# A change to a kernel

A Trainium2 kernel in raw Bass. Each change is traced through the code before it is run; then its result is given, and at the end why.

## The inputs

From the reference program:

~~~python
kernel_name = 'mk_conv_preact_d2_conv_nchw512_r2_ba38c7'
~~~

The reference program's inputs, by name, type and shape:

~~~text
x: float32 [4, 256, 32, 32]
L0_conv_ln_w: float32 [256]
L0_conv_ln_b: float32 [256]
L0_conv_q_w: float32 [256, 256]
L0_conv_k_w: float32 [256, 256]
L0_conv_v_w: float32 [256, 256]
L0_conv_o_w: float32 [256, 256]
L0_conv_W1: float32 [8, 32, 32]
L0_conv_b1: float32 [8, 1, 32]
L0_conv_ttt_ln_w: float32 [8, 32]
L0_conv_ttt_ln_b: float32 [8, 32]
L0_conv_lr_w: float32 [8, 1, 256]
L0_conv_lr_b: float32 [8, 1, 1]
L0_conv_tok_idx_delta: float32 [16]
L0_conv_post_w: float32 [256]
L0_conv_post_b: float32 [256]
L1_conv_W: float32 [256, 281]
L1_conv_bias: float32 [256]
~~~

## The kernel

This version passes the check below. Parts that the changes do not touch are left out, as marked.

~~~python
from contextlib import ExitStack
import numpy as np
import concourse.bass as bass
from concourse import mybir
F32 = mybir.dt.float32
ALU = mybir.AluOpType
ACT = mybir.ActivationFunctionType
AX = mybir.AxisListType
ds = bass.ds
P = 128
B, C, H, W_ = 4, 256, 32, 32
N = H * W_
NT = B * N
J = C // P
NH, HD, CS = 8, 32, 16
NC = N // CS
E = 2
BLK = 512
NBLK = NT // BLK
PER = N // BLK
GROUP = 8
KS = 5
S = KS * KS
PAD = KS // 2
RB = 4
NRB = H // RB
# ... lines 27 to 33 stand in the diff
def columns(widths):
    at, out = 0, {}
    for name, w in widths.items():
        out[name] = (at, w)
        at += w
# ... lines 39 to 41 left out
def build(nc, x, out, wq, wk, wv, wo, wlr, wx, ws, params, consts, rope):
    ctx = ExitStack()
    with ctx:
        def sb(name, shape):
            return ctx.enter_context(nc.sbuf_tensor(name, shape, F32))
        def sem(name):
            return ctx.enter_context(nc.semaphore(name))
        X = sb("X", [P, J, NT])
        KP = sb("KP", [P, J, NT])
        QP = sb("QP", [P, J, NT])
        KN = sb("KN", [P, J, NT])
        TT = sb("TT", [P, J, NT])
        par = sb("par", [P, NPARAM])
# ... lines 55 to 61 stand in the diff
        used = [0]
        def scol(n):
            used[0] += n
            assert used[0] <= 512
            return small[:, used[0] - n:used[0]]
# ... lines 67 to 73 stand in the diff
        b0 = scol(HD)
        stat = scol(J * B * 2 * 6)
        mv = scol(J * B * 2)
# ... lines 77 to 83 stand in the diff
                return v
            r = eng.alloc_register(f"count{len(counts)}")
            counts.append(r)
            eng.reg_mov(r, v)
            return eng.snap(r, min_val=1, max_val=1 << 12)
        class Carve:
            def __init__(self):
                self.at = 0
            def __call__(self, *dims):
# ... lines 93 to 97 left out
                    return v
                names = "abcdef"[:len(dims)]
                return v.rearrange(f"p ({' '.join(names)}) -> p {' '.join(names)}",
                                   **dict(zip(names, dims)))
# ... lines 102 to 107 stand in the diff
            return cst[0:rows, at + i:at + i + n]
        ident, mean_c, mean_g = ccol("ident"), ccol("mean_c"), ccol("mean_g")
        def group_norm(block, src, tag, extra_vector=None, extra_loads=None):
            s_bn, s_mv, s_g1, s_gc, s_dev, s_g2, s_var, s_sd, s_r, s_a = (
                sem(f"{tag}_{n}") for n in ("bn", "mv", "g1", "gc", "dev", "g2", "var", "sd", "r", "a"))
            s_in = [sem(f"{tag}_in{b}") for b in range(B)]
            s_par = sem(f"{tag}_par")
# ... lines 115 to 120 left out
            def _(dve):
                for b in range(B):
                    for j in range(J):
# ... lines 124 to 126 left out
                        for h in range(PER):
                            nc.vector.bn_stats(
                                st[:, PER * k + h, :],
                                src[:, j, b * N + h * BLK:b * N + (h + 1) * BLK]).then_inc(s_bn, 1)
# ... lines 131 to 135 left out
                nc.vector.tensor_copy(gm, PS[:, 0, 0:2 * B * J]).then_inc(s_gc, 1)
                dve.wait_ge(s_gc, 1)
                dve.wait_ge(s_mv, B * J)
                m2 = mv.rearrange("p (k t) -> p k t", t=2)
                g2 = gm.rearrange("p (k t) -> p k t", t=2)
                nc.vector.tensor_tensor(gdev, m2[:, :, 0], g2[:, :, 0], ALU.subtract).then_inc(s_dev, 1)
# ... lines 142 to 167 left out
        s_k0 = sem("s_k0")
# ... lines 169 to 174 left out
        with nc.Block() as block:
            s_d = sem("derive")
            def derive(dve, s_par):
# ... lines 178 to 183 left out
                nc.vector.tensor_scalar(neg_g, pcol("g", 0, E), -1.0, None, ALU.mult).then_inc(s_d, 1)
                nc.vector.tensor_tensor(bbg, pcol("bb", 0, E), pcol("g", 0, E), ALU.mult).then_inc(s_d, 1)
# ... lines 186 to 188 left out
                link(nc.vector.tensor_tensor(tok, ccol("inv_t"), pcol("delta", 0, CS), ALU.add))
# ... lines 190 to 195 left out
                link(nc.vector.tensor_scalar(upd_mask, ccol("emask"), tok[:, CS - 1:CS], -1.0,
                                             ALU.mult, ALU.mult))
                link(nc.vector.tensor_scalar(ones_blk[:, :], ccol("chunk_ones"), tok[:, CS - 1:CS], -1.0,
                                             ALU.mult, ALU.mult))
# ... lines 200 to 205 left out
                link(nc.vector.scalar_tensor_tensor(
                    b0, gdev[:, J:J + 1].broadcast_to([P, HD]), -1.0 / HD, pcol("b1_row", 0, HD),
                    ALU.mult, ALU.add))
            @block.gpsimd
# ... lines 210 to 216 stand in the diff
        sq = carve(J, BLK)
        sd = carve(BLK)
        kc, ksw = carve(2, BLK), carve(2, BLK)
        wkv = carve(J, 2 * C)
# ... lines 221 to 225 left out
        def layer_norm(tag, src, sq, sd, eps, w, b, scale):
            q = {n: sem(f"{tag}_{n}") for n in ("in", "mean", "xc", "sq", "var", "sd", "rs", "xh", "xn")}
# ... lines 228 to 244 left out
            def act_square(act, i, first):
                if not first:
                    act.wait_ge(q["var"], i + 0)
                for j in range(J):
                    act.wait_ge(s_k0, 2)
                    act.wait_ge(q["xc"], i * J + j + 1)
                    nc.scalar.activation(sq[:, j, :], tile(i, j), ACT.Square).then_inc(q["sq"], 1)
# ... lines 252 to 268 left out
                    nc.vector.tensor_tensor(tile(i, j), tile(i, j), sd, ALU.mult).then_inc(q["xh"], 1)
            def act_affine(act, i):
                for j in range(J):
                    act.wait_ge(s_k0, 2)
                    act.wait_ge(q["xh"], i * J + j + 1)
                    nc.scalar.activation(tile(i, j), tile(i, j), ACT.Identity, scale=pcol(w, j),
                                         bias=pcol(b, j)).then_inc(q["xn"], 1)
# ... lines 276 to 285 left out
        with nc.Block() as block:
# ... lines 287 to 344 left out
                def body(i, first, last):
                    pe.wait_ge(q1["xn"], i * J + J)
                    if not last:
                        pe_mean(pe, i + 1, False)
                    for m in range(3):
                        proj(i, m, first)
                    if not last:
                        pe_var(pe, i + 1, False)
                    for m in range(3, NPJ):
                        proj(i, m, first)
# ... lines 355 to 377 left out
                def body(i, first, last):
                    if not last:
                        dve_center(dve, i + 1)
                    for m in range(2):
                        rope_in(i, m, first)
                    if not last:
                        dve_scale(dve, i + 1)
                    for m in range(2, 2 * J):
                        rope_in(i, m, first)
                    if not first:
                        finish_target(i - 1)
# ... lines 389 to 398 left out
            def _(pool):
                def rope_out(i, m):
# ... lines 401 to 403 left out
                    done = value(pool, i * (2 * J) + (m + 1))
# ... lines 405 to 409 left out
                    nc.gpsimd.tensor_tensor(dst, ksw[:, t, :], kc[:, t, :], ALU.add).then_inc(s_rope, 1)
# ... lines 411 to 415 left out
            def _(act):
                def v_out(i, j):
                    act.wait_ge(s_proj, i * NPJ + 2 * J + j + 1)
                    nc.scalar.activation(TT[:, j, ds(i * BLK, BLK)], PS[:, 2 + 2 * J + j, :], ACT.Identity,
                                         scale=neg_g[:, j:j + 1], bias=bbg[:, j:j + 1]).then_inc(s_tt, 1)
                def lr_out(i):
                    act.wait_ge(s_proj, i * NPJ + NPJ)
                    nc.scalar.activation(X[0:NH, 0, ds(i * BLK, BLK)], PS[0:NH, 2, :], ACT.Identity,
                                         bias=pcol("lr_b", rows=NH)).then_inc(s_lr, 1)
# ... lines 425 to 428 left out
                def body(i, last):
                    if not last:
                        norm(i + 1, False)
                    for j in range(J):
                        v_out(i, j)
                    lr_out(i)
# ... lines 435 to 439 left out
                    act_a(act, i + 2)
                    body(i, False)
                body(NBLK - 2, False)
                body(NBLK - 1, True)
# ... lines 444 to 456 stand in the diff
                        tr = nc.tensor.transpose(PS[:, 0, (s * B + b) * NH:(s * B + b + 1) * NH],
                                                 X[0:NH, 0, b * N + s * P:b * N + (s + 1) * P],
                                                 ident[0:NH, 0:NH])
                tr.then_inc(s_tr, 1)
                pe.wait_ge(s_cp, 1)
                for n in range(8):
                    if n >= 2:
                        pe.wait_ge(s_mask, n - 1)
# ... lines 465 to 472 stand in the diff
                    dve.wait_ge(s_spread, n + 1)
                    if n:
                        dve.wait_ge(s_lrh, n)
                    nc.vector.tensor_tensor(
                        lrm.rearrange("p (k h) -> p k h", h=NH),
                        PS[:, 1 + n % 2, 0:256].rearrange("p (k h) -> p k h", h=NH),
                        ccol("headmask").unsqueeze(1).broadcast_to([P, 8 * B, NH]), ALU.mult).then_inc(s_mask, 1)
                    dve.wait_ge(s_mask, n + 1)
                    nc.vector.tensor_reduce(
                        lrh.rearrange("p (s n) b -> p s n b", n=8)[:, :, n, :],
                        lrm.rearrange("p (s b h) -> p s b h", b=B, h=NH), AX.X, ALU.add).then_inc(s_lrh, 1)
            @block.sync
            def _(sp):
                sp.wait_ge(s_tr, 1)
                for k in range(J):
                    for a2 in range(2):
                        for e in range(E):
                            a = 2 * k + a2
                            r = 2 * HD * a2 + HD * e
                            sp.dma_start(X[HD * a:HD * a + HD, e, :], QP[r:r + HD, k, :]).then_inc(s_qperm, 16)
# ... lines 493 to 564 stand in the diff
                            for e in range(E):
                                o = 2 * HD * a2 + HD * e
                                for b in range(B):
                                    nc.tensor.matmul(PS[o:o + HD, WB + k, b * HD:b * HD + HD],
                                                     KHX[p][HD * a:HD * a + HD, e, b, :],
                                                     GL[p][HD * a:HD * a + HD, b, :],
# ... lines 571 to 749 stand in the diff
                def out_store(c):
                    act.wait_ge(q["zt"], c + 1)
# ... lines 752 to 785 stand in the diff
                sp.wait_ge(s_qperm, 16 * 2 * J * E)
        carve = Carve()
        sq, sd = carve(J, BLK), carve(BLK)
        with nc.Block() as block:
            s_pre, s_wo, s_o, s_x1 = (sem(n) for n in ("pre", "wo", "o", "x1"))
            s_xr = [sem(f"xr{b}") for b in range(B)]
            def add_bias(act, i, j):
                act.wait_ge(s_pre, i * J + j + 1)
                return nc.scalar.activation(blk_of(TT[:, j, :], i), blk_of(TT[:, j, :], i), ACT.Identity,
                                            bias=pcol("bb", j))
            q2, ot, act_a, pe_mean, dve_center, act_square, pe_var, act_sd, dve_scale, act_affine = \
# ... lines 797 to 803 left out
            def _(pe):
                pe.wait_ge(s_wo, 16)
                def body(i, first, last):
                    pe.wait_ge(q2["xn"], i * J + J)
                    if not last:
                        pe_mean(pe, i + 1, False)
                    for m in range(J):
                        if m == J - 1 and not last:
                            pe_var(pe, i + 1, False)
                        if not first:
                            pe.wait_ge(s_x1, (i - 1) * J + m + 1)
                        for j in range(J):
                            mm = nc.tensor.matmul(PS[:, 2 + m, :], wsm[:, j, m * P:(m + 1) * P], ot(i, j),
                                                  start=(j == 0), stop=(j == J - 1))
                        mm.then_inc(s_o, 1)
# ... lines 819 to 867 left out
        NXP = J * XW * W_
        XP = [flat(KP)[:, s * NXP:(s + 1) * NXP].rearrange("p (j r x) -> p j r x", j=J, x=W_)
# ... lines 870 to 875 left out
        carve = Carve()
        DST, SRC = [], [G.rearrange("p (r w) -> p r w", w=RW * XW)]
        at = [flat(QP), NG]
        for k, (r, w, _, kept) in enumerate(STAGES):
# ... lines 880 to 896 left out
        with nc.Block() as block:
# ... lines 898 to 984 left out
                def body(b, first):
                    for k, (r, w, sh, kept) in enumerate(STAGES):
                        dve.wait_ge(s_tmp, b * NS + k + 1)
                        nc.vector.scalar_tensor_tensor(DST[k], SRC[k][:, :, 0:kept], ccol("shift_off", k, 1),
                                                       TMP[k], ALU.mult, ALU.add).then_inc(s_st, 1)
                    dve.wait_ge(s_st, b * NS + NS)
                    D = DST[-1].rearrange("p (a r) w -> p a (r w)", r=KS)
                    nc.vector.tensor_tensor(DSQ, D, D, ALU.mult).then_inc(s_dsq, 1)
                    dve.wait_ge(s_dsq, b + 1)
                    nc.vector.tensor_reduce(nrm, DSQ, AX.X, ALU.add).then_inc(s_dss, 1)
                    dve.wait_ge(s_dsd, b + 1)
                    nc.vector.reciprocal(nrm, nrm).then_inc(s_dr, 1)
                    dve.wait_ge(s_dr, b + 1)
                    if not first:
                        dve.wait_ge(s_dt, b + 0)
                    nc.vector.tensor_tensor(DN, D, nrm.unsqueeze(2).broadcast_to([P, NRB, S]), ALU.mult
                                            ).then_inc(s_dn, 1)
# ... lines 1002 to 1005 left out
            def _(act):
# ... lines 1007 to 1040 left out
                def relu(b, p, first):
                    if not first:
                        act.wait_ge(s_out[p], (b - p) * (CV * 8))
                    for k in range(CV):
                        h, o = divmod(k, J)
                        act.wait_ge(s_conv, b * CV + k + 1)
                        nc.scalar.activation(YB[p][:, k, :], PS[:, 6 + k % 2, :], ACT.Relu,
                                             bias=pcol("conv_b", o)).then_inc(s_relu, 1)
# ... lines 1049 to 1061 left out
                stages(B - 1)
                dt_copy(B - 1, False)
                relu(B - 1, 1, False)
def constants():
    p = np.arange(P)
# ... lines 1067 to 1072 stand in the diff
    c["emask"] = row_e[:, None] == np.arange(E)
    c["emask_k"] = ((p // HD) % E)[:, None] == np.arange(E)
    col_e, col_t = np.divmod(np.arange(E * CS), CS)
    c["causal"] = (row_e[:, None] == col_e) & (row_t[:, None] <= col_t)
    c["headmask"] = (row_head[:, None] == np.arange(NH)) / HD
# ... lines 1078 to 1086 left out
    rope = np.stack([np.tile(np.concatenate([cos, cos]), (P // HD, 1)),
                     np.tile(np.concatenate([-sin, sin]), (P // HD, 1))], 1)
# ... lines 1089 to 1130 left out
~~~

## The check

Each version is built for the chip and then run in the instruction-level simulator with its race detector on. The run must end, and the outputs must be finite and agree with the reference within bounds. A version can fail by a data race, a semaphore race, a deadlock, NaN or inf, wrong values, a read of memory that it has not written, or a refusal by the build. The simulator fills memory that was never written with NaN and refuses most reads of bytes that still belong to an earlier tile.

## Change 1, to the kernel above

~~~diff
--- before.py
+++ after.py
@@ -27,7 +27,7 @@
 RW = RB + 2 * PAD
 XW = W_ + 2 * PAD
 EPS_GN, EPS_LN, EPS_IN, EPS_NORM = 1e-5, 1e-5, 1e-6, 1e-6
-CONST = dict(ident=P, mean_c=P, mean_g=P, chunk_ones=P, emask=E, emask_k=E, causal=E * CS, headmask=NH, inv_t=CS,
+CONST = dict(ident=P, center_h=P, mean_c=P, mean_g=P, chunk_ones=P, emask=E, emask_k=E, causal=E * CS, headmask=NH, inv_t=CS,
              shift_on=7, shift_off=7, spread=8 * P)
 PARAM = dict(ln_w=J, ln_b=J, post_w=J, post_b=J, conv_b=J, g=E, bb=E, g_row=HD, b1_row=HD,
              delta=CS, lr_b=1, w1=J * HD)
@@ -55,7 +55,7 @@
         small = sb("small", [P, 512])
         lrh = sb("lrh", [P, NC, B])
         wsm = sb("wsm", [P, J, C])
-        work = sb("work", [P, 6720])
+        work = sb("work", [P, 7424])
         def pcol(name, i=0, n=1, rows=P):
             at = PARAM_AT[name][0] + i
             return par[0:rows, at:at + n]
@@ -67,7 +67,8 @@
         gn_a, gn_c = scol(B * J), scol(B * J)
         eps5, eps6 = scol(1), scol(1)
         neg_g, bbg = scol(E), scol(E)
-        g2row = scol(HD)
+        gpair = scol(2 * HD)
+        g2row = gpair[:, HD:2 * HD]
         amask = scol(E * CS)
         upd_mask = scol(E)
         w0 = scol(J * HD)
@@ -77,7 +78,7 @@
         gm = scol(J * B * 2)
         gdev = scol(J * B)
         tok = scol(CS)
-        neg_mean = scol(B)
+        one = scol(1)
         counts = []
         def value(eng, v):
             if isinstance(v, int):
@@ -102,6 +103,7 @@
         PS = ctx.enter_context(nc.psum_tensor("PS", [P, 8, BLK], F32))
         cst = sb("cst", [P, NCONST])
         ones_blk = sb("ones_blk", [P, P])
+        mask2 = sb("mask2", [P, B * 2 * E * CS])
         def ccol(name, i=0, n=None, rows=P):
             at, w = CONST_AT[name]
             n = w - i if n is None else n
@@ -210,7 +212,8 @@
             def _(pool):
                 pool.memset(eps5, EPS_GN).then_inc(s_k0, 1)
                 pool.memset(eps6, EPS_IN).then_inc(s_k0, 1)
-                pool.memset(neg_mean, -1.0 / HD).then_inc(s_k0, 1)
+                pool.memset(one, 1.0).then_inc(s_k0, 1)
+                pool.memset(gpair[:, 0:HD], 1.0).then_inc(s_k0, 1)
             group_norm(block, X, "gn1", derive, first_loads)
         carve = Carve()
         cosT, sinT = carve(N), carve(N)
@@ -444,13 +447,27 @@
         lrt = work[:, 0:NBLK * B * NH].rearrange("p (s b h) -> p s b h", s=8, b=B)
         lrm = work[:, 256:512]
         with nc.Block() as block:
-            s_sig, s_tr, s_cp, s_spread, s_mask, s_lrh, s_qperm = (
-                sem(n) for n in ("sig", "lr_tr", "lr_cp", "lr_spread", "lr_mask", "lr_h", "qperm"))
+            s_sig, s_tr, s_cp, s_spread, s_mask, s_lrh, s_qperm, s_ct, s_ctc = (
+                sem(n) for n in ("sig", "lr_tr", "lr_cp", "lr_spread", "lr_mask", "lr_h", "qperm", "center",
+                                 "centered"))
+            NCT = 4
             @block.scalar
             def _(act):
                 nc.scalar.activation(X[0:NH, 0, :], X[0:NH, 0, :], ACT.Sigmoid).then_inc(s_sig, 1)
+                for n in range(J * NBLK):
+                    act.wait_ge(s_ct, n + 1)
+                    nc.scalar.activation(TT[:, n % J, (n // J) * BLK:(n // J + 1) * BLK], PS[:, 3 + n % NCT, :],
+                                         ACT.Copy).then_inc(s_ctc, 1)
             @block.tensor
             def _(pe):
+                def center(n):
+                    if n >= NCT:
+                        pe.wait_ge(s_ctc, n - NCT + 1)
+                    nc.tensor.matmul(PS[:, 3 + n % NCT, :], ccol("center_h"),
+                                     TT[:, n % J, (n // J) * BLK:(n // J + 1) * BLK], start=True, stop=True
+                                     ).then_inc(s_ct, 1)
+                for n in range(NCT):
+                    center(n)
                 pe.wait_ge(s_sig, 1)
                 for b in range(B):
                     for s in range(8):
@@ -465,8 +482,16 @@
                     nc.tensor.matmul(PS[:, 1 + n % 2, 0:256], ccol("spread", n * P, P),
                                      lrt.rearrange("p s b h -> p (s b h)"), start=True, stop=True
                                      ).then_inc(s_spread, 1)
+                    if NCT + n < J * NBLK:
+                        center(NCT + n)
+                for n in range(NCT + 8, J * NBLK):
+                    center(n)
             @block.vector
             def _(dve):
+                m4 = mask2.rearrange("p (b s m) -> p b s m", b=B, s=2)
+                nc.vector.tensor_copy(m4[:, :, 0, :], amask.unsqueeze(1).broadcast_to([P, B, E * CS]))
+                nc.vector.tensor_copy(m4[:, :, 1, :].rearrange("p b (e t) -> p b e t", e=E),
+                                      upd_mask.unsqueeze(1).unsqueeze(3).broadcast_to([P, B, E, CS]))
                 dve.wait_ge(s_tr, 1)
                 nc.vector.tensor_copy(lrt.rearrange("p s b h -> p (s b h)"), PS[:, 0, 0:256]).then_inc(s_cp, 1)
                 for n in range(8):
@@ -493,72 +518,83 @@
         carve = Carve()
         KT2 = [carve(J * B, E, CS) for _ in range(2)]
         QT2 = [carve(J * B, E, CS) for _ in range(2)]
-        R = [carve(J, B, HD + CS) for _ in range(2)]
+        R = [carve(J, B, HD + 2 * CS) for _ in range(2)]
         TK = [carve(2, B, E, CS) for _ in range(2)]
         TKH = [carve(2, B, HD) for _ in range(2)]
         KHX = [carve(E, B, HD) for _ in range(2)]
-        AM = [carve(B, E, CS) for _ in range(2)]
+        S1 = [carve(B * 2, CS) for _ in range(2)]
+        AM = [carve(B, 2, E, CS) for _ in range(2)]
         Bs = [carve(B, HD) for _ in range(2)]
-        Z, SQ, XH, GR = (carve(B, HD) for _ in range(4))
+        ZP, XP = carve(2, B, HD), carve(2, B, HD)
+        SQ, Y0, Y1, YL, WX = (carve(B, HD) for _ in range(5))
         GL = [carve(B, HD) for _ in range(2)]
-        Y = carve(2, B, HD)
-        ZQ, SQQ, ZN, ZT = (carve(B, HD) for _ in range(4))
-        ss, sd1, rl, m12 = carve(B), carve(B), carve(B), carve(2, B)
-        sz, mx, mcor = carve(B), carve(B), carve(B)
+        ZQ = [carve(B, HD) for _ in range(2)]
+        SQQ, ZN, ZT = (carve(B, HD) for _ in range(3))
+        sz = carve(2 * B)
+        ss, sd1, rl, m2, m2r = (carve(B) for _ in range(5))
         ssq, sdq = carve(B), carve(B)
         def bc(v, n=HD):
             return v.unsqueeze(2).broadcast_to([P, v.shape[1], n])
-        def grow(v):
-            return v.unsqueeze(1).broadcast_to([P, B, HD])
         WB, BB, ZB, QB = 0, 2, (3, 4), (5, 6)
+        ZW = HD + 2 * CS
         with nc.Block() as block:
-            names = ("init wcopy bcopy kt2 qt2 qr stage tkh khx base qbase am z sq ss sd r xh y1 y yp m w v u "
-                     "rl gl upd attn sz mx mx2 mc mcor zq sqq ssq sdq rq zn zt ot").split()
+            names = ("init wcopy bcopy kt2 qt2 qr kr stage tkh khx base qbase corr s1 am z sq sz zc ss sd r xp "
+                     "y yl yp m mr w rl gl upd attn zq sqq ssq sdq rq zn zt ot").split()
             q = {n: sem(f"scan_{n}") for n in names}
             def chunk(t, c):
                 return t.rearrange("p j (b n) -> p (j b) n", b=B)[:, :, ds(c * CS, CS)]
+            def past(c, n):
+                return c >= n if isinstance(c, int) else n <= 2
+            def run_chunks(eng, body):
+                body(0, 0)
+                body(1, 1)
+                with eng.Fori(1, NC // 2 - 2) as pair:
+                    c = pair * 2
+                    body(c, 0)
+                    body(c + 1, 1)
+                for c in range(NC - 4, NC):
+                    body(c, c % 2)
+            is_last = lambda c: isinstance(c, int) and c == NC - 1
+            near_end = lambda c: isinstance(c, int) and c >= NC - 2
             @block.tensor
             def _(pe):
                 for k in range(J):
                     nc.tensor.matmul(PS[:, WB + k, 0:B * HD].rearrange("p (b d) -> p b d", b=B), ident,
-                                     grow(w0[:, k * HD:(k + 1) * HD]), start=True, stop=True,
-                                     skip_group_check=True)
+                                     w0[:, k * HD:(k + 1) * HD].unsqueeze(1).broadcast_to([P, B, HD]),
+                                     start=True, stop=True, skip_group_check=True)
                 nc.tensor.matmul(PS[:, BB, 0:B * HD].rearrange("p (b d) -> p b d", b=B), ident,
-                                 grow(b0), start=True, stop=True, skip_group_check=True).then_inc(q["init"], 1)
-                def body(c, p, early):
-                    last_but_one, now = value(pe, c - 1), value(pe, c + 1)
+                                 b0.unsqueeze(1).broadcast_to([P, B, HD]), start=True, stop=True,
+                                 skip_group_check=True).then_inc(q["init"], 1)
+                def add_b(bank, width, p):
+                    return nc.tensor.matmul(
+                        PS[:, bank, 0:B * width].rearrange("p (b n) -> p b n", b=B)[:, :, 0:HD], ident, Bs[p],
+                        start=False, stop=False, skip_group_check=True)
+                def base(n, p, ready, state):
                     pe.wait_ge(q["init"], 1)
-                    pe.wait_ge(q["kt2"], now)
-                    pe.wait_ge(q["qr"], c + 1)
-                    pe.wait_ge(q["wcopy"], c + 1)
-                    if not early:
-                        pe.wait_ge(q["am"], last_but_one)
+                    pe.wait_ge(q["kt2"], ready)
+                    pe.wait_ge(q["qr"], ready)
+                    pe.wait_ge(q["kr"], min(n + 1, NC - 1) if isinstance(n, int) else ready)
+                    pe.wait_ge(q["wcopy"], state)
+                    pe.wait_ge(q["bcopy"], state)
                     for b in range(B):
                         for k in range(J):
                             for a2 in range(2):
                                 r, a = 2 * HD * a2, 2 * k + a2
-                                mm = nc.tensor.matmul(
-                                    PS[HD * a:HD * a + HD, ZB[p], b * 48:b * 48 + 48],
+                                nc.tensor.matmul(
+                                    PS[HD * a:HD * a + HD, ZB[p], b * ZW:b * ZW + ZW],
                                     KT2[p][r:r + 64, k * B + b, :, :].rearrange("p e t -> p (e t)"),
-                                    R[p][r:r + 64, k, b, :], start=True, stop=True, skip_group_check=True)
-                    mm.then_inc(q["base"], 1)
-                    pe.wait_ge(q["init"], 1)
-                    pe.wait_ge(q["qt2"], now)
-                    if not early:
-                        pe.wait_ge(q["zq"], last_but_one)
-                    for b in range(B):
-                        for k in range(J):
-                            for a2 in range(2):
-                                r, a = 2 * HD * a2, 2 * k + a2
-                                mm = nc.tensor.matmul(
-                                    PS[HD * a:HD * a + HD, QB[p], b * HD:b * HD + HD],
-                                    QT2[p][r:r + 64, k * B + b, :, :].rearrange("p e t -> p (e t)"),
-                                    R[p][r:r + 64, k, b, 0:HD], start=(b == 0), stop=False,
+                                    R[p][r:r + 64, k, b, :], start=(b == 0), stop=False,
                                     skip_group_check=True)
-                    mm.then_inc(q["qbase"], 1)
-                    pe.wait_ge(q["init"], 1)
-                    pe.wait_ge(q["khx"], now)
-                    pe.wait_ge(q["gl"], now)
+                def grads(o, width, bank, p, part):
+                    for a in range(4):
+                        for b in range(B):
+                            mm = nc.tensor.matmul(PS[HD * a:HD * a + HD, bank, b * width:b * width + HD],
+                                                  AM[p][HD * a:HD * a + HD, b, part, :, :].rearrange(
+                                                      "p e t -> p (e t)"),
+                                                  GL[p][HD * a:HD * a + HD, b, :],
+                                                  start=False, stop=True, skip_group_check=True)
+                    return mm
+                def update(p):
                     for k in range(J):
                         for a2 in range(2):
                             a = 2 * k + a2
@@ -571,179 +607,210 @@
                                                      start=False, stop=True, skip_group_check=True)
                     nc.tensor.matmul(PS[:, BB, 0:B * HD], ones_blk[:, :], GL[p].rearrange("p b d -> p (b d)"),
                                      start=False, stop=True, skip_group_check=True).then_inc(q["upd"], 1)
+                def body(c, p):
+                    o = 1 - p
+                    done, now, nxt = value(pe, c), value(pe, c + 1), value(pe, c + 2)
+                    before = value(pe, c - 1) if past(c, 2) else None
+                    if past(c, 1):
+                        pe.wait_ge(q["init"], 1)
+                        pe.wait_ge(q["gl"], done)
+                        pe.wait_ge(q["am"], done)
+                        pe.wait_ge(q["s1"], now)
+                        grads(c, ZW, ZB[p], o, 1).then_inc(q["corr"], 1)
+                        pe.wait_ge(q["init"], 1)
+                        pe.wait_ge(q["khx"], done)
+                        update(o)
+                        grads(c, HD, QB[o], o, 0).then_inc(q["attn"], 1)
+                    else:
+                        base(0, 0, 1, 1)
+                        add_b(ZB[0], ZW, 0).then_inc(q["base"], 1)
+                    if not is_last(c):
+                        base(c + 1, o, nxt, now)
+                        add_b(ZB[o], ZW, p).then_inc(q["base"], 1)
                     pe.wait_ge(q["init"], 1)
-                    pe.wait_ge(q["am"], now)
-                    for a in range(4):
-                        for b in range(B):
-                            mm = nc.tensor.matmul(PS[HD * a:HD * a + HD, QB[p], b * HD:b * HD + HD],
-                                                  AM[p][HD * a:HD * a + HD, b, :, :].rearrange("p e t -> p (e t)"),
-                                                  GL[p][HD * a:HD * a + HD, b, :],
-                                                  start=False, stop=True, skip_group_check=True)
-                    mm.then_inc(q["attn"], 1)
-                body(0, 0, True)
-                body(1, 1, True)
-                with pe.Fori(1, NC // 2) as pair:
-                    c = pair * 2
-                    body(c, 0, False)
-                    body(c + 1, 1, False)
+                    pe.wait_ge(q["qt2"], now)
+                    pe.wait_ge(q["wcopy"], now)
+                    pe.wait_ge(q["bcopy"], now)
+                    if past(c, 2):
+                        pe.wait_ge(q["zq"], before)
+                    for b in range(B):
+                        for k in range(J):
+                            for a2 in range(2):
+                                r, a = 2 * HD * a2, 2 * k + a2
+                                nc.tensor.matmul(
+                                    PS[HD * a:HD * a + HD, QB[p], b * HD:b * HD + HD],
+                                    QT2[p][r:r + 64, k * B + b, :, :].rearrange("p e t -> p (e t)"),
+                                    R[o][r:r + 64, k, b, 0:HD], start=(b == 0), stop=False,
+                                    skip_group_check=True)
+                    add_b(QB[p], HD, p).then_inc(q["qbase"], 1)
+                run_chunks(pe, body)
+                pe.wait_ge(q["gl"], NC)
+                pe.wait_ge(q["am"], NC)
+                grads(NC, HD, QB[1], 1, 0).then_inc(q["attn"], 1)
             @block.vector
             def _(dve):
                 def rows_of(c, p):
                     dve.wait_ge(q["stage"], c + 1)
+                    if past(c, 2) and not (isinstance(c, int) and c == 2):
+                        dve.wait_ge(q["khx"], c - 1)
+                    elif past(c, 2):
+                        dve.wait_ge(q["khx"], 1)
                     nc.vector.transpose(TKH[p].rearrange("p s b d -> p (s b d)"),
                                         TK[p].rearrange("p s b e t -> p (s b e t)")).then_inc(q["tkh"], 1)
-                def out_rows(c, p):
-                    dve.wait_ge(q["attn"], c + 1)
-                    nc.vector.tensor_tensor(ZQ, PS[:, QB[p], 0:B * HD].rearrange("p (b d) -> p b d", b=B),
-                                            Bs[p], ALU.add).then_inc(q["zq"], 1)
-                def out_norm(c, first):
+                def out_var(c):
                     dve.wait_ge(q["sqq"], c + 1)
                     nc.vector.tensor_reduce(ssq, SQQ, AX.X, ALU.add).then_inc(q["ssq"], 1)
+                def out_r(c):
                     dve.wait_ge(q["sdq"], c + 1)
                     nc.vector.reciprocal(sdq, sdq).then_inc(q["rq"], 1)
-                    dve.wait_ge(q["rq"], c + 1)
-                    nc.vector.tensor_tensor(ZN, ZQ, bc(sdq), ALU.mult).then_inc(q["zn"], 1)
+                def out_turn(c):
                     dve.wait_ge(q["zn"], c + 1)
-                    if not first:
-                        dve.wait_ge(q["ot"], c + 0)
                     nc.vector.transpose(ZT.rearrange("p b d -> p (b d)"), ZN.rearrange("p b d -> p (b d)")
                                         ).then_inc(q["zt"], 1)
-                def body(c, p, first, last):
-                    T = TKH[p][:, 0, :, :]
-                    zb = PS[:, ZB[p], 0:B * 48].rearrange("p (b n) -> p b n", b=B)
-                    dve.wait_ge(q["base"], c + 1)
-                    dve.wait_ge(q["bcopy"], c + 1)
-                    nc.vector.tensor_tensor(Z, zb[:, :, 0:HD], Bs[p], ALU.add).then_inc(q["z"], 1)
-                    if not first:
-                        dve.wait_ge(q["attn"], c + 0)
-                    for e in range(E):
-                        a = nc.vector.scalar_tensor_tensor(
-                            AM[p][:, :, e, :], zb[:, :, HD:HD + CS], 1.0,
-                            amask[:, e * CS:(e + 1) * CS].unsqueeze(1).broadcast_to([P, B, CS]),
-                            ALU.add, ALU.mult)
-                    a.then_inc(q["am"], 1)
+                def body(c, p):
+                    zb = PS[:, ZB[p], 0:B * ZW].rearrange("p (b n) -> p b n", b=B)[:, :, 0:HD]
+                    flat2 = lambda v: v.rearrange("p s b d -> p (s b) d")
+                    if past(c, 1):
+                        dve.wait_ge(q["corr"], c + 0)
+                    else:
+                        dve.wait_ge(q["base"], 1)
+                    nc.vector.tensor_tensor(ZP, zb.unsqueeze(1).broadcast_to([P, 2, B, HD]),
+                                            gpair.rearrange("p (s d) -> p s d", s=2).unsqueeze(2).broadcast_to(
+                                                [P, 2, B, HD]), ALU.mult).then_inc(q["z"], 1)
                     dve.wait_ge(q["z"], c + 1)
-                    if not first:
-                        dve.wait_ge(q["mx"], c + 0)
-                    nc.vector.tensor_reduce(sz, Z, AX.X, ALU.add).then_inc(q["sz"], 1)
+                    nc.vector.tensor_reduce(sz, flat2(ZP), AX.X, ALU.add).then_inc(q["sz"], 1)
                     dve.wait_ge(q["sq"], c + 1)
                     nc.vector.tensor_reduce(ss, SQ, AX.X, ALU.add).then_inc(q["ss"], 1)
-                    if not first:
-                        out_rows(c - 1, 1 - p)
+                    dve.wait_ge(q["sz"], c + 1)
+                    nc.vector.scalar_tensor_tensor(
+                        flat2(ZP), sz.unsqueeze(2).broadcast_to([P, 2 * B, HD]), -1.0 / HD, flat2(ZP),
+                        ALU.mult, ALU.add).then_inc(q["zc"], 1)
                     dve.wait_ge(q["sd"], c + 1)
                     nc.vector.reciprocal(sd1, sd1).then_inc(q["r"], 1)
                     dve.wait_ge(q["r"], c + 1)
-                    nc.vector.tensor_tensor(XH, Z, bc(sd1), ALU.mult).then_inc(q["xh"], 1)
-                    dve.wait_ge(q["xh"], c + 1)
-                    nc.vector.tensor_tensor(GR, XH, grow(g2row), ALU.mult).then_inc(q["y1"], 1)
-                    dve.wait_ge(q["y1"], c + 1)
-                    nc.vector.tensor_tensor(Y[:, 0, :, :], GR, T, ALU.add).then_inc(q["y"], 1)
+                    dve.wait_ge(q["zc"], c + 1)
+                    nc.vector.tensor_tensor(XP, ZP, sd1.unsqueeze(1).unsqueeze(3).broadcast_to([P, 2, B, HD]),
+                                            ALU.mult).then_inc(q["xp"], 1)
+                    dve.wait_ge(q["xp"], c + 1)
+                    nc.vector.tensor_tensor(Y0, XP[:, 1, :, :], TKH[p][:, 0, :, :], ALU.add).then_inc(q["y"], 1)
                     dve.wait_ge(q["y"], c + 1)
-                    nc.vector.tensor_tensor(Y[:, 1, :, :], Y[:, 0, :, :], XH, ALU.mult).then_inc(q["yp"], 1)
+                    nc.vector.tensor_tensor(Y1, Y0, XP[:, 0, :, :], ALU.mult).then_inc(q["yp"], 1)
                     dve.wait_ge(q["yp"], c + 1)
-                    nc.vector.tensor_reduce(m12, Y, AX.X, ALU.add).then_inc(q["m"], 1)
+                    nc.vector.tensor_reduce(m2, Y1, AX.X, ALU.add).then_inc(q["m"], 1)
                     dve.wait_ge(q["m"], c + 1)
-                    nc.vector.scalar_tensor_tensor(GR, XH, -1.0 / HD, bc(m12[:, 1, :]), ALU.mult, ALU.mult
-                                                   ).then_inc(q["w"], 1)
+                    dve.wait_ge(q["rl"], c + 1)
+                    nc.vector.scalar_tensor_tensor(m2r, m2, -1.0 / HD, rl, ALU.mult, ALU.mult
+                                                   ).then_inc(q["mr"], 1)
+                    dve.wait_ge(q["mr"], c + 1)
+                    nc.vector.tensor_tensor(WX, XP[:, 0, :, :], bc(m2r), ALU.mult).then_inc(q["w"], 1)
                     dve.wait_ge(q["w"], c + 1)
-                    nc.vector.tensor_tensor(GR, GR, Y[:, 0, :, :], ALU.add).then_inc(q["v"], 1)
-                    dve.wait_ge(q["v"], c + 1)
-                    dve.wait_ge(q["mcor"], c + 1)
-                    nc.vector.scalar_tensor_tensor(GR, bc(m12[:, 0, :]), -1.0 / HD, GR, ALU.mult, ALU.add
-                                                   ).then_inc(q["u"], 1)
-                    dve.wait_ge(q["u"], c + 1)
-                    nc.vector.tensor_tensor(GL[p], GR, bc(rl), ALU.mult).then_inc(q["gl"], 1)
-                    if not last:
+                    dve.wait_ge(q["yl"], c + 1)
+                    nc.vector.tensor_tensor(GL[p], WX, YL, ALU.add).then_inc(q["gl"], 1)
+                    if past(c, 2):
+                        out_turn(c - 2)
+                    if past(c, 1):
+                        out_var(c - 1)
+                    if not is_last(c):
                         rows_of(c + 1, 1 - p)
-                    if not first:
-                        out_norm(c - 1, early_out(c))
-                early_out = lambda c: isinstance(c, int) and c == 1
+                    if past(c, 1):
+                        out_r(c - 1)
                 rows_of(0, 0)
-                body(0, 0, True, False)
-                body(1, 1, False, False)
-                with dve.Fori(1, NC // 2 - 1) as pair:
-                    c = pair * 2
-                    body(c, 0, False, False)
-                    body(c + 1, 1, False, False)
-                body(NC - 2, 0, False, False)
-                body(NC - 1, 1, False, True)
-                out_rows(NC - 1, 1)
-                out_norm(NC - 1, False)
+                run_chunks(dve, body)
+                out_turn(NC - 2)
+                out_var(NC - 1)
+                out_r(NC - 1)
+                out_turn(NC - 1)
             @block.gpsimd
             def _(pool):
-                def prepare(c, p, early):
-                    if not early:
-                        pool.wait_ge(q["qbase"], c - 1)
+                def prepare(c, p):
+                    if past(c, 2):
+                        pool.wait_ge(q["base"], c - 1)
                     nc.gpsimd.tensor_tensor(
                         KT2[p], chunk(KP, c).unsqueeze(2).broadcast_to([P, J * B, E, CS]),
                         ccol("emask_k").unsqueeze(1).unsqueeze(3).broadcast_to([P, J * B, E, CS]),
                         ALU.mult).then_inc(q["kt2"], 1)
                     nc.gpsimd.tensor_copy(R[p].rearrange("p k b n -> p (k b) n")[:, :, HD:HD + CS],
                                           chunk(QP, c)).then_inc(q["qr"], 1)
-                    if not early:
+                    if past(c, 2):
                         pool.wait_ge(q["tkh"], c - 1)
                     nc.gpsimd.tensor_copy(TK[p][:, 0, :, :, :].rearrange("p b e t -> p e b t"),
                                           TT.rearrange("p e (b n) -> p e b n", b=B)[:, :, :, ds(c * CS, CS)])
                     nc.gpsimd.tensor_copy(TK[p][:, 1, :, :, :].rearrange("p b e t -> p e b t"),
                                           KN.rearrange("p e (b n) -> p e b n", b=B)[:, :, :, ds(c * CS, CS)]
                                           ).then_inc(q["stage"], 1)
-                def khx(c, p, early):
+                def khx(c, p):
                     pool.wait_ge(q["tkh"], c + 1)
-                    if not early:
+                    if past(c, 2):
                         pool.wait_ge(q["upd"], c - 1)
                     nc.gpsimd.tensor_tensor(
                         KHX[p], TKH[p][:, 1, :, :].unsqueeze(1).broadcast_to([P, E, B, HD]),
                         upd_mask.unsqueeze(2).unsqueeze(3).broadcast_to([P, E, B, HD]), ALU.mult
                     ).then_inc(q["khx"], 1)
-                def body(c, p, first, last, early):
-                    khx(c, p, early)
+                def masks(c, p):
+                    pool.wait_ge(q["s1"], c + 1)
+                    if past(c, 2):
+                        pool.wait_ge(q["attn"], c - 1)
+                    nc.gpsimd.tensor_tensor(
+                        AM[p].rearrange("p b s e t -> p (b s) e t"),
+                        S1[p].unsqueeze(2).broadcast_to([P, 2 * B, E, CS]),
+                        mask2.rearrange("p (k e t) -> p k e t", e=E, t=CS), ALU.mult).then_inc(q["am"], 1)
+                def out_norm(c, p):
+                    pool.wait_ge(q["rq"], c + 1)
+                    nc.gpsimd.tensor_tensor(ZN, ZQ[p], bc(sdq), ALU.mult).then_inc(q["zn"], 1)
+                def body(c, p):
+                    if not near_end(c):
+                        prepare(c + 2, p)
+                    if past(c, 2):
+                        out_norm(c - 2, p)
                     pool.wait_ge(q["r"], c + 1)
-                    if not first:
-                        pool.wait_ge(q["gl"], c + 0)
                     nc.gpsimd.tensor_tensor(rl, sd1, lrh[:, ds(c, 1), :].squeeze(1), ALU.mult
                                             ).then_inc(q["rl"], 1)
-                    pool.wait_ge(q["sz"], c + 1)
-                    nc.gpsimd.tensor_tensor(mx, sz, sd1, ALU.mult).then_inc(q["mx"], 1)
-                    pool.wait_ge(q["mx"], c + 1)
-                    nc.gpsimd.tensor_tensor(mx, mx, neg_mean, ALU.mult).then_inc(q["mx2"], 1)
-                    pool.wait_ge(q["mx2"], c + 1)
-                    pool.wait_ge(q["m"], c + 1)
-                    nc.gpsimd.tensor_tensor(mcor, mx, m12[:, 1, :], ALU.mult).then_inc(q["mc"], 1)
-                    pool.wait_ge(q["mc"], c + 1)
-                    nc.gpsimd.tensor_tensor(m12[:, 0, :], mcor, m12[:, 0, :], ALU.add).then_inc(q["mcor"], 1)
-                    if not first:
-                        pool.wait_ge(q["zq"], c + 0)
-                        nc.gpsimd.tensor_tensor(SQQ, ZQ, ZQ, ALU.mult).then_inc(q["sqq"], 1)
-                    if not last:
-                        prepare(c + 2, p, False)
-                prepare(0, 0, True)
-                prepare(1, 1, True)
-                body(0, 0, True, False, True)
-                body(1, 1, False, False, True)
-                with pool.Fori(1, NC // 2 - 1) as pair:
-                    c = pair * 2
-                    body(c, 0, False, False, False)
-                    body(c + 1, 1, False, False, False)
-                body(NC - 2, 0, False, True, False)
-                body(NC - 1, 1, False, True, False)
-                pool.wait_ge(q["zq"], NC)
-                nc.gpsimd.tensor_tensor(SQQ, ZQ, ZQ, ALU.mult).then_inc(q["sqq"], 1)
+                    pool.wait_ge(q["rl"], c + 1)
+                    pool.wait_ge(q["y"], c + 1)
+                    nc.gpsimd.tensor_tensor(YL, Y0, bc(rl), ALU.mult).then_inc(q["yl"], 1)
+                    khx(c, p)
+                    if not is_last(c):
+                        masks(c + 1, 1 - p)
+                prepare(0, 0)
+                prepare(1, 1)
+                masks(0, 0)
+                run_chunks(pool, body)
+                out_norm(NC - 2, 0)
+                out_norm(NC - 1, 1)
             @block.scalar
             def _(act):
                 wb = PS[:, WB:WB + J, 0:B * HD].rearrange("p k (b d) -> p k b d", b=B)
-                def state(c, p):
+                def state_w(p):
                     for k in range(J):
                         w = nc.scalar.activation(R[p][:, k, :, 0:HD], wb[:, k, :, :], ACT.Copy)
-                    w.then_inc(q["wcopy"], 1)
+                    return w
+                def state_b(p):
                     nc.scalar.activation(Bs[p], PS[:, BB, 0:B * HD].rearrange("p (b d) -> p b d", b=B),
                                          ACT.Copy).then_inc(q["bcopy"], 1)
-                def qt2(c, p, early):
-                    if not early:
+                def next_k(c, p):
+                    if past(c, 2):
+                        act.wait_ge(q["base"], c - 1)
+                    nc.scalar.activation(R[p].rearrange("p k b n -> p (k b) n")[:, :, HD + CS:ZW],
+                                         chunk(KP, c + 1), ACT.Copy).then_inc(q["kr"], 1)
+                def qt2(c, p):
+                    if past(c, 2):
                         act.wait_ge(q["qbase"], c - 1)
                     for e in range(E):
                         a = nc.scalar.activation(QT2[p][:, :, e, :], chunk(QP, c), ACT.Copy,
                                                  scale=ccol("emask_k", e, 1))
                     a.then_inc(q["qt2"], 1)
+                def products(c, p):
+                    act.wait_ge(q["base"], c + 1)
+                    nc.scalar.activation(
+                        S1[p].rearrange("p (b s) t -> p b (s t)", b=B),
+                        PS[:, ZB[p], 0:B * ZW].rearrange("p (b n) -> p b n", b=B)[:, :, HD:ZW],
+                        ACT.Identity, bias=one).then_inc(q["s1"], 1)
+                def out_copy(c, p):
+                    act.wait_ge(q["attn"], c + 1)
+                    nc.scalar.activation(ZQ[p], PS[:, QB[p], 0:B * HD].rearrange("p (b d) -> p b d", b=B),
+                                         ACT.Copy).then_inc(q["zq"], 1)
+                    act.wait_ge(q["zq"], c + 1)
+                    nc.scalar.activation(SQQ, ZQ[p], ACT.Square).then_inc(q["sqq"], 1)
                 def out_sd(c):
                     act.wait_ge(q["ssq"], c + 1)
                     nc.scalar.activation(sdq, ssq, ACT.Sqrt, bias=eps6, scale=1.0 / HD).then_inc(q["sdq"], 1)
@@ -752,34 +819,37 @@
                     nc.scalar.activation(
                         TT.rearrange("p e (b n) -> p e b n", b=B)[:, :, :, ds(c * CS, CS)],
                         ZT.rearrange("p b (e t) -> p e b t", e=E), ACT.Copy).then_inc(q["ot"], 1)
-                def body(c, p, first, last):
+                def body(c, p):
                     act.wait_ge(q["z"], c + 1)
-                    nc.scalar.activation(SQ, Z, ACT.Square).then_inc(q["sq"], 1)
+                    nc.scalar.activation(SQ, ZP[:, 0, :, :], ACT.Square).then_inc(q["sq"], 1)
                     act.wait_ge(q["ss"], c + 1)
                     nc.scalar.activation(sd1, ss, ACT.Sqrt, bias=eps6, scale=1.0 / HD).then_inc(q["sd"], 1)
-                    if not last:
-                        qt2(c + 1, 1 - p, early_q(c))
-                    if not last:
-                        act.wait_ge(q["upd"], c + 1)
-                        if not first:
-                            act.wait_ge(q["zq"], c + 0)
-                        state(c + 1, 1 - p)
-                    if not first:
+                    if past(c, 1):
+                        act.wait_ge(q["upd"], c + 0)
+                        state_w(1 - p).then_inc(q["wcopy"], 1)
+                        state_b(p)
+                        out_copy(c - 1, 1 - p)
+                    if not is_last(c):
+                        products(c + 1, 1 - p)
+                        qt2(c + 1, 1 - p)
+                    if not isinstance(c, int) or c + 3 < NC:
+                        next_k(c + 2, p)
+                    if past(c, 1):
                         out_sd(c - 1)
-                        out_store(c - 1)
-                early_q = lambda c: isinstance(c, int) and c == 0
+                    if past(c, 2):
+                        out_store(c - 2)
+                next_k(0, 0)
+                next_k(1, 1)
                 act.wait_ge(q["init"], 1)
-                state(0, 0)
-                qt2(0, 0, True)
-                body(0, 0, True, False)
-                body(1, 1, False, False)
-                with act.Fori(1, NC // 2 - 1) as pair:
-                    c = pair * 2
-                    body(c, 0, False, False)
-                    body(c + 1, 1, False, False)
-                body(NC - 2, 0, False, False)
-                body(NC - 1, 1, False, True)
+                state_w(0)
+                state_w(1).then_inc(q["wcopy"], 1)
+                state_b(0)
+                products(0, 0)
+                qt2(0, 0)
+                run_chunks(act, body)
+                out_copy(NC - 1, 1)
                 out_sd(NC - 1)
+                out_store(NC - 2)
                 out_store(NC - 1)
             @block.sync
             def _(sp):
@@ -1067,6 +1137,7 @@
     row_e, row_t, row_head = (p // CS) % E, p % CS, 4 * ((p // CS) % E) + p // HD
     c = {}
     c["ident"] = np.eye(P)
+    c["center_h"] = np.eye(P) - (p[:, None] // HD == p[None, :] // HD) / HD
     c["mean_c"] = np.full((P, P), 1.0 / C)
     c["mean_g"] = (p[:, None] // GROUP == p[None, :] // GROUP) / GROUP
     c["chunk_ones"] = p[:, None] // CS == p[None, :] // CS
~~~

### Trace

1. Hunks in diff order.
 - `CONST`: adds `center_h` (128 columns), and `work` grows from 6720 to 7424.
 - `small`: `gpair` (64) holds `g2row` in its upper half; `one` replaces `neg_mean`. `mask2` (256 floats) is new.
 - Pool memsets of `one` and `gpair[:, 0:HD]`, both on `s_k0`.
 - Learning-rate block: `center(n)` matmuls over TT through banks 3 to 6, `s_ct`/`s_ctc`, and DVE copies into `mask2`.
 - Scan carve: R widens to 64, adds S1, a two-part AM, ZP/XP, YL and double ZQ.
 - Scan PE: `base(c+1)` is computed one chunk early, then corrected through `corr`.
 - Scan DVE, Pool and ACT are rewritten, and `out_turn` loses its `ot` wait.
 - `constants()` gets `center_h`.

2. Does everything fit? Five big tensors take 163840 B; work 29696; cst 1738*4 = 6952; small 2048; lrh 1024; wsm 2048; mask2 1024; ones_blk 512; par 636. The sum is 207780 B against about 212,800, so the printed tensors fit with about 5,000 B left.
 Scan carve: KT2 512, QT2 512, R 1024, TK 512, TKH 512, KHX 512, S1 256, AM 512, Bs 256, ZP/XP 512, five singles 640, GL 256, ZQ 256, three singles 384, small ones 36. The total is 6692, under 7424. The printed `scol` requests total 369 of 512.

3. Is the centering block ordered? PE issues n=0..3, then n=4..11 in the spread loop, then 12..15; from n=4 it waits `s_ctc >= n-3`, so bank `3 + n % 4` has been drained. ACT writes a TT block only after `s_ct >= n+1`, and each block is used once. Spread uses banks 1 and 2, and transposes use bank 0. `center_h` is symmetric and block-diagonal over 32 partitions, which matches a head's rows. This closes.

4. Is the algebra the same? `base(c+1)` uses `R[o]`, holding the state after the updates of chunks 0..c-1, plus `Bs[p]`. `corr` in body c+1 adds chunk c's gradients through `AM[..., 1, ...]`, which is (k·k'+1) times `upd_mask`, the +1 coming from `bias=one`. That is the missing update of W and b. The gradient formerly subtracted mean(Y0) and x̂·mean(Y1); now `ZP` halves and TT are centered first. The forms agree when z is centered, as the `b0` line suggests for b; the w0 line is left out.

5. Accumulation flags: per quadrant, `start=(b == 0)` clears the bank's bits, and b=1..3 overwrite clear columns. `add_b` and `grads` follow with `start=False` and add. Columns reach 4*64 = 256. The Trainium skill's PSUM page gives exactly this clearing rule, so the sums hold.

6. Progress of the pipeline. Start: ACT `next_k(0)`, `next_k(1)`, then `init`, wcopy=1, bcopy=1; Pool kt2=2, qr=2; PE `base(0)` needs 1, 1, 1, 1 and kr 1. ACT `products(0)` gives s1=1, and Pool `masks(0)` am=1.
 Middle, c=10: PE needs gl 10, am 10, s1 11 for corr=10; khx 10 for upd=10; then kt2 12, kr 12, wcopy 11 for base=12. Pool's `prepare(11)` ran in body 9, ACT's `next_k(11)` in body 9, and ACT's body 10 gives wcopy 11 after upd 10. No cycle.
 Last: `base(63)` waits `min(64, 63)` = 63, and `next_k(0..62)` gives 63. The Fori covers c=2..59, then 60..63 in Python. Deadlock is closed.

7. Buffer reuse, middle trip. `R[o]` is rewritten after upd c, past its readers in body c-2. AM waits `attn`; S1 is covered by PE's `am` wait before `base`; GL by `corr`; `sdq` by `out_turn`'s `zn` wait preceding `out_var`. SQ reads ZP before the in-place centering, since DVE waits `sq`. These close.

8. Who reads bank 3 at chunk 0? ACT `products(0, 0)` waits `base >= 1` and reads `PS[:, ZB[0], ...]` columns 32..63 of each group. DVE body 0 takes the else branch, `dve.wait_ge(q["base"], 1)`, and reads `zb` in the same bank and all quadrants. Does anything put one after the other? For c>=1 yes: PE waits `s1 >= c+1` before `corr`, and DVE waits `corr`. At c=0 no corr exists, and DVE's first other wait is `stage >= 1` in `rows_of(0, 0)`, which comes from Pool `prepare(0)` and says nothing about `s1`. Both engines may be released by the same increment. The PSUM page counts two readers on one bank and quadrant as a collision, disjoint columns included. This stays open as a fault.

9. ZT without the `ot` wait. Middle: ACT `out_store(c-2)` in body c reads ZT; DVE `out_turn(c-1)` in body c+1 comes after its wait `sq >= c+2`, an ACT instruction later in that FIFO. Ordered.
 End: ACT body 63 issues `out_sd(62)`, then `out_store(61)`, reading ZT. DVE after body 63 issues `out_turn(62)`, waiting `zn >= 63`. That comes from Pool after `rq >= 63`, from DVE after `sdq >= 63`, which is `out_sd(62)`, issued before `out_store(61)`. The chain never passes the read, so the ZT write is unordered with it.
 The same shape repeats: `out_sd(63)` precedes `out_store(62)`, while `out_turn(63)` depends only on `sdq >= 64`. No remaining line waits `ot`.

10. Weighing. Capacity, flags, algebra and progress hold on the printed lines. Two places lack order: the double read of bank 3 at chunk 0, met first, and the ZT overwrite in the last two trips. Both are absences in the semaphore chain on every schedule, though a detector tolerant of readers would leave only the ZT pair. The forecast is a data race.

Verdict before the run: it fails with a data race (chance of passing: 12 in 100).

### Result

The version failed with a data race.

~~~text
PsumBankConflict: PSUM bank conflict (core 0): Activation READ(PS) and the earlier DVE READ(PS) both use PSUM bank 3, partitions 0-31, and nothing orders them: the earlier instruction is DVE instruction #188 and engine Activation is only synchronized with DVE instructions through #186.
Prior Instruction I-1963 : DVE TensorTensor wait:S[scan_base]>=1 out=[dt.float32@work_set+4608:[[7424, 128], [1, 256]]] in=[dt.float32@PS_set+1536:[[4096, 128], [0, 2], [64, 4], [1, 32]], dt.float32@small_set+22:[[512, 128], [32, 2], [0, 4], [1, 32]]] op=AluOpType.mult  update:S[scan_z]++1
Current Instruction I-2473 : ACT Activation wait:S[scan_base]>=1 out=[dt.float32@work_set+3584:[[7424, 128], [1, 128]]] in=[dt.float32@PS_set+1568:[[4096, 128], [64, 4], [1, 32]], dt.float32@small_set+368:[[512, 128], [1, 1]], 1, 0] func=ActivationFunctionType.Identity  update:S[scan_s1]++1
~~~

## Trying a fix

Step 8 found this: I-2473, `products(0, 0)`, and I-1963, chunk 0's `ZP` product, both wait only `scan_base>=1` and read bank 3. The DVE read needs `s1 >= 1`, as `corr` supplies later. Step 9's open `ZT` overwrites need `ot` waits before the last two `out_turn` calls.

~~~diff
--- before.py
+++ after.py
@@ -675,4 +675,5 @@
                     else:
                         dve.wait_ge(q["base"], 1)
+                        dve.wait_ge(q["s1"], 1)
                     nc.vector.tensor_tensor(ZP, zb.unsqueeze(1).broadcast_to([P, 2, B, HD]),
                                             gpair.rearrange("p (s d) -> p s d", s=2).unsqueeze(2).broadcast_to(
@@ -717,7 +718,9 @@
                 rows_of(0, 0)
                 run_chunks(dve, body)
+                dve.wait_ge(q["ot"], NC - 2)
                 out_turn(NC - 2)
                 out_var(NC - 1)
                 out_r(NC - 1)
+                dve.wait_ge(q["ot"], NC - 1)
                 out_turn(NC - 1)
             @block.gpsimd
~~~

`products(0, 0)` precedes ACT's first wait on `z`, so the `s1` wait adds no cycle. `ot` reaches 62 after `out_store(61)` and 63 after `out_store(62)`; both depend only on earlier `out_turn`, `out_var` and `out_r` calls, so the tail drains. No space is added. The remaining risk is a fault that the early stop at chunk 0 hid, in a later reuse or in the values of the centered form. Chance of passing: 80 in 100.

The patched version passed the check.

The run confirms that the patched version passes in the simulator; it was not run on a chip. The patch cures the fault and gives up only overlap: chunk 0's two bank 3 reads, and the last stores of ZT beside the next transposes. No run tested the `ot` waits alone, so they are not proven. The forecast's "depend only on" is false for both stores. In ACT's queue `out_store(61)` also stands behind the `upd` wait and `out_copy(62, 0)` of body 63, and `out_store(62)` behind `out_copy(NC - 1, 1)`; each `out_copy` waits for PE's `attn`. None of these waits needs a DVE instruction that comes after the new `ot` wait it would hold up, so the tail still drains.

## Why change 1 failed

The deciding rule is in the message and in the Trainium skill's PSUM page: two engines may not use one bank and quadrant unordered, reads against reads and disjoint columns included. In the earlier kernel both the state columns and the product columns of a `ZB` bank were read by DVE alone, in its own queue.

A chip would be exposed too: that page reports `PSUM_COLLISION`, status 1004, and mostly wrong data for colliding ScalarE and VectorE reads. Whether the two reads would overlap in time here is not run.

The trace in hindsight. The forecast was right. Step 8 decided it, and the message confirms its pair of reads. Step 9's second fault, ZT overwritten by `out_turn(NC - 2)` and `out_turn(NC - 1)` while `out_store` may still read it, was not reported by the failing run. The patched version does not have it: it waits for `ot` at 62 and 63, the counts of stores 0 to 61 and 0 to 62. Whether the checker would object to ZT alone is not run. Step 10's doubt about a detector tolerant of readers is settled: it objects. Step 4 rested partly on the left-out w0 line.

To carry over. When a change gives a second engine its own read of a PSUM bank, check that every trip, the peeled first one included, orders that read against the other engine's accesses to the same bank and quadrant. Two such reads that are released by one increment, with nothing else between them, are a conflict, even on disjoint columns.
